# A change to a kernel

A Trainium2 kernel in raw Bass for eight cores. Each change is traced through the code before it is run; then its result is given, and at the end why.

## The inputs

From the reference program:

~~~python
kernel_name = 'mk_seq_preln_d2_jaxref_1024_bb2b7e'
~~~

The reference program's inputs, by name, type and shape, before any split over the cores:

~~~text
L0_attn_x: float32 [8, 2048, 1024]
L0_attn_Wz: float32 [1024, 1024]
L0_attn_bz: float32 [1024]
L0_attn_Wh: float32 [1024, 1024]
L0_attn_bh: float32 [1024]
L0_attn_gamma: float32 [1024]
L0_attn_beta: float32 [1024]
L0_ffn_W_fc: float32 [4096, 1024]
L0_ffn_b_fc: float32 [4096]
L0_ffn_A_fc: float32 [16, 1024]
L0_ffn_B_fc: float32 [4096, 16]
L0_ffn_W_proj: float32 [1024, 4096]
L0_ffn_b_proj: float32 [1024]
L0_ffn_A_proj: float32 [16, 4096]
L0_ffn_B_proj: float32 [1024, 16]
L1_attn_time_decay: float32 [1024]
L1_attn_time_first: float32 [1024]
L1_attn_time_mix_k: float32 [1, 1, 1024]
L1_attn_time_mix_v: float32 [1, 1, 1024]
L1_attn_time_mix_r: float32 [1, 1, 1024]
L1_attn_Wk: float32 [1024, 1024]
L1_attn_Wv: float32 [1024, 1024]
L1_attn_Wr: float32 [1024, 1024]
L1_attn_Wo: float32 [1024, 1024]
L1_ffn_weight: float32 [1024, 1024]
L1_ffn_aux_weight1: float32 [1024, 1024]
L1_ffn_aux_weight2: float32 [1024, 1024]
L1_ffn_bias: float32 [1024]
~~~

## The kernel

This version passes the check below. Parts that the changes do not touch are left out, as marked.

~~~python
import numpy as np
import concourse.bass as bass
import concourse.mybir as mybir
from concourse.bass_utils import run_bass_kernel_spmd
F32 = mybir.dt.float32
BF16 = mybir.dt.bfloat16
AF = mybir.ActivationFunctionType
OP = mybir.AluOpType
AX = mybir.AxisListType
P = 128
D = 1024
KT = 8
N = 512
NT = 4
T = N * NT
LN_EPS = 1e-5
MAGIC = 12582912.0
R_LOW = 40.0
KB = 1024
STEPS = 14
LNEXP = "natural_log_exp_and_others"
SIGM = "sigmoid_and_others"
GELU = "gelu_and_others"
NO = (0,) * STEPS
HALF = (slice(0, 4), slice(4, 8))
LN1_AT = {0: {0: range(0, 4), 1: range(4, 8)}, 1: {3: range(0, 4), 4: range(4, 8)}, 2: {4: range(0, 4), 5: range(4, 8)}}
ROW1_AT = {0: 1, 1: 4, 2: 5}
HS_LATE = {6: range(0, 4), 7: range(4, 7)}
HS_SOON = {3: range(0, 2), 4: range(2, 4), 5: range(4, 5), 6: range(5, 6), 7: range(6, 7)}
HS_AT = {0: HS_SOON, 1: HS_LATE, 2: HS_LATE, 3: HS_SOON}
COMP = {1: (4, 4, 4, 4, 0, 0, 0, 0, 4, 4, 4, 4, 0, 0)}
FILL = {0: (1, 1, 1, 2, 2, 2, 2, 2, 3, 2, 2, 2, 1, 1), 1: (3, 3, 3, 2, 2, 2, 3, 2, 3, 2, 2, 3, 2, 2),
        2: (2, 2, 2, 0, 0, 0, 0, 0, 0, 0, 0, 0, 0, 0)}
QUANT = {1: (0, 0, 0, 0, 0, 0, 0, 0, 0, 0, 0, 0, 2, 2), 2: (1, 1, 1, 2, 2, 2, 2, 2, 3, 2, 2, 2, 2, 2),
         3: (2, 2, 2, 2, 2, 2, 2, 2, 3, 2, 2, 2, 2, 2)}
FFCAP = {2: (1, 1, 1, 1, 1, 1, 2, 2, 3, 2, 2, 2, 2, 2), 3: (1, 1, 1, 1, 1, 1, 2, 2, 3, 2, 2, 2, 2, 2)}
POST_Q, POST_F = 2, 3
def group(i):
    hf, r = divmod(i, 24)
    if r < 16:
        return "fc", hf, 16 * hf + r, 8 * hf + r // 4
    return "pr", hf, r - 16, 8 * hf + 4 + (r - 16) // 2
def plan():
    quant, ff, n, i, step = {}, {}, 0, 0, 0
# ... lines 45 to 48 left out
        before = i
# ... lines 50 to 59 left out
def max_of(c):
    w, r = divmod(c, 32)
    return (r // 16) * 8 + 4 * w + (r % 16) // 4, r % 4
def quant_buf(n):
    return n % 2 if n < Q_EARLY else (n - Q_EARLY) % 4
Q_EARLY = 18
PAIR_ORDER = [("l", 0), ("l", 1), ("h", 0), ("x", 0), ("l", 2), ("h", 1), ("x", 1), ("l", 3), ("h", 2), ("x", 2),
              ("h", 3), ("x", 3)]
class Ev:
    def __init__(self, nc, name, by, known):
        self.sem = nc.alloc_semaphore(name)
        self.by = by
        self.known = known
        self.count = {}
        self.total = 0
    def mark(self, *key):
        self.total += self.by
        self.count[key] = self.total
        return self.sem
    def at(self, *key):
        return self.sem, (self.known[key] if self.known is not None else self.by)
    def end(self):
        return self.sem, (max(self.known.values()) if self.known is not None else self.by)
class Gate:
    def __init__(self, e):
        self.e = e
        self.met = {}
    def wait_ge(self, sem, val):
        if self.met.get(sem.name, 0) < val:
            self.e.wait_ge(sem, val)
            self.met[sem.name] = val
class Ring:
    def __init__(self, banks):
        self.free = [(b, None) for b in banks]
        self.bank = {}
    def take(self, *key):
        b, before = self.free.pop(0)
        self.bank[key] = b
        return b, before
    def give(self, *key):
        self.free.append((self.bank[key], key))
def program(nc, known):
    def din(name, shape, dt=F32):
        return nc.dram_tensor(name, shape, dt, kind="ExternalInput").ap()
    def dint(name, shape):
        return nc.dram_tensor(name, shape, BF16, kind="Internal").ap()
    XT = din("XT", [P, NT, KT, N])
    WZ = din("WZ", [P, KT, D])
    WH = din("WH", [P, KT, D])
    WQ = din("WQ", [16, P, 4 * D])
    LORI = din("LORI", [P, 4 * D])
    KVR = din("KVR", [8, P, 3 * D])
    WO = din("WO", [2, P, 4 * D])
# ... lines 113 to 115 left out
    SMI = din("SMI", [P, 128])
    QD = dint("QD", [16, P, 4 * D])
    KVRD = dint("KVRD", [8, P, 3 * D])
    WOD = dint("WOD", [2, P, 4 * D])
    WCD = dint("WCD", [2, P, KT, N])
    XND = dint("XND", [NT, P, KT, N])
    YT = nc.dram_tensor("YT", [P, NT, KT, N], F32, kind="ExternalOutput").ap()
    base = 4224
    def at(name, off, shape, dt):
        return nc.alloc_sbuf_tensor_at(name, shape, dt, offset=base + off)
    oW, oH, oXB, oXF = 64 * KB, 96 * KB + 64, 112 * KB + 64, 128 * KB + 64
    oQS, oFP, oHM, oLO = 136 * KB + 64, 144 * KB + 64, 168 * KB + 64, 184 * KB + 64
    oSC = 192 * KB + 64
    oMU, oMV, oCS = oSC + 16512, oSC + 20608, oSC + 24704
    X = [at("X%d" % t, t * 16 * KB, [P, KT, N], F32) for t in range(NT)]
    MB = [at("MB%d" % i, (48 + 4 * i) * KB, [P, D], F32) for i in range(4)]
    WZb = at("WZB", oW, [P, KT, D], BF16)
    WHb = at("WHB", oW + 16 * KB, [P, KT, D], BF16)
    H = at("H", oH, [P, KT, N], F32)
    XB = [at("XB%d" % i, oXB + 8 * KB * i, [P, KT, N], BF16) for i in range(2)]
    A1b = at("A1B", oQS, [P, KT, D], BF16)
    W1b = at("W1B", oQS, [P, KT, D], BF16)
    A2b = at("A2B", oFP + 8 * KB, [P, KT, D], BF16)
    WCe = at("WCE", oFP + 8 * KB, [P, KT, D], BF16)
    PPb = at("PPB", oHM, [P, KT, D], BF16)
    CG = [at("CG%d" % i, oSC + 4 * KB * i, [P, N], F32) for i in range(2)]
    SG = [at("SG%d" % i, oSC + 4 * KB * i + 2 * KB, [P, N], F32) for i in range(2)]
    TMP = at("TMP", oSC + 8 * KB, [P, 2, N], F32)
    LOR = at("LOR", oLO, [P, 4 * D], BF16)
    QB = [at("QB%d" % i, o, [P, D], F32) for i, o in enumerate((oQS, oQS + 4 * KB, oSC + 8 * KB, oMU))]
    SQT = at("SQT", oMV + 2 * KB, [P, N], F32)
    XF = at("XF", oXF, [P, KT, N], BF16)
    FP = [at("FP%d" % i, oFP + 8 * KB * i, [P, 4 * D], BF16) for i in range(3)]
    HM = at("HM", oHM, [P, 16, N], BF16)
    LW = [at("LW%d" % i, oW + 8 * KB * i, [P, 4 * D], BF16) for i in range(3)]
    XN = [at("XN%d" % i, oW + 24 * KB + 2080 * i, [P, N + 4], F32) for i in range(2)]
    DX = [at("DX%d" % i, oW + 24 * KB + 4160 + 2 * KB * i, [P, N], F32) for i in range(2)]
    XM = [at("XK", oH, [P, KT, N], BF16), at("XV", oH + 8 * KB, [P, KT, N], BF16), at("XR", oXB, [P, KT, N], BF16)]
    RWb = at("RW", oXB + 8 * KB, [P, KT, N], BF16)
    NUM = [at("NUM%d" % i, oQS + 2 * KB * i, [P, N], F32) for i in range(4)]
    DEN = [at("DEN%d" % i, oLO + 2 * KB * i, [P, N], F32) for i in range(4)]
    HX = [at("HX%d" % i, o, [P, 4, N], F32) for i, o in enumerate((oQS, oLO))]
    EK = [at("EK%d" % i, oSC + 2 * KB * i, [P, N], F32) for i in range(2)]
    ER = [at("ER%d" % i, oSC + 4 * KB + 2 * KB * i, [P, N], F32) for i in range(2)]
    ALF = at("ALF", oSC + 8 * KB, [P, N + 8], F32)
    BET = at("BET", oSC + 8 * KB + 2112, [P, N + 8], F32)
    SQC = [at("SQC%d" % i, o, [P, N], BF16) for i, o in enumerate((oSC + 12416, oSC + 14464, oMV))]
    SQQ = [at("SQQ%d" % i, o + KB, [P, N], BF16) for i, o in enumerate((oSC + 12416, oSC + 14464, oMV))]
    MU = [at("MU%d" % i, o, [P, N], F32) for i, o in enumerate((oMU, oMV))]
    RS = [at("RS%d" % i, o + 2 * KB, [P, N], F32) for i, o in enumerate((oMU, oMV))]
    ONES = at("ONES", oCS, [P, P], BF16)
    ONE1 = at("ONE1", oCS + 256, [1, P], F32)
    SM = at("SM", oCS + 768, [P, 128], F32)
    DR = at("DR", oCS + 1280, [P, 32], F32)
    MX = at("MX", oCS + 1408, [P, 40], F32)
    QS = at("QS", oCS + 1568, [P, 16], F32)
    CAR = at("CAR", oCS + 1632, [P, 64], F32)
    PS = nc.alloc_psum_tensor("PS", [P, 8 * N], F32)
    evs = {}
    def ev(name, by=1):
        evs[name] = Ev(nc, name, by, None if known is None else known[name])
        return evs[name]
    def bc(ap2, k):
        return ap2.unsqueeze(1).broadcast_to([P, k, N])
    def ps(b):
        return PS[:, b * N:(b + 1) * N]
    te, ve, se, ge, sy = nc.tensor, nc.vector, nc.scalar, nc.gpsimd, nc.sync
    tw, vw, sw, gw, yw = Gate(te), Gate(ve), Gate(se), Gate(ge), Gate(sy)
    XIN = {(t, h): ev("xin%d%d" % (t, h), 16) for t in range(NT) for h in range(2)}
    SMD = ev("sm_in", 16)
    WZD = [ev("wz_in%d" % h, 16) for h in range(2)]
    WHD = [ev("wh_in%d" % h, 16) for h in range(2)]
    A1D, A2D, W1D = ev("a1_in", 16), ev("a2_in", 16), ev("w1_in", 16)
    LORD, WCO = ev("lor_in", 16), ev("wc_out", 16)
    KVRC, WOC = ev("kvr_cast", 16), ev("wo_cast", 16)
    MBD = [ev("max_in%d" % i, 16) for i in range(4)]
    QBD = [ev("quant_in%d" % i, 16) for i in range(4)]
    QDO = [ev("quant_out%d" % i, 16) for i in range(3)]
    XNO = [ev("x2n_out%d" % i, 16) for i in range(2)]
    XFD = ev("x2n_in", 16)
    FPD = [ev("ffn_w_in%d" % i, 16) for i in range(3)]
    LWD = [ev("l1_w_in%d" % i, 16) for i in range(3)]
    YOUT = {(t, h): ev("y_out%d%d" % (t, h), 16) for t in range(NT) for h in range(2)}
    CONST, DR1 = ev("const"), ev("dr1")
    RED, MXALL, QSC = ev("reduced"), ev("max_all"), ev("scale")
    G_, U_, SC = ev("gate_g"), ev("gate_u"), ev("scan_h")
    CARH = ev("carry_h")
    VAR = ev("var")
    HSUB, HMUL, X1 = ev("h_sub"), ev("h_mul"), ev("x1")
    XSUB, XH = ev("x1_sub"), ev("x1_hat")
    QR, QW = ev("quant_round"), ev("quant_w")
    X2 = ev("x2")
    MIXC, MIX = ev("mix_chain"), ev("mix_out")
    KMX, KVM, ALFI, SCA, SCB = ev("k_max"), ev("kv_mul"), ev("scan_init"), ev("scan_a"), ev("scan_b")
    N1, D1, CARC, D2 = ev("num1"), ev("den1"), ev("carry_ab"), ev("den2")
    X3, L4S, X4, YO = ev("x3"), ev("ln4_sub"), ev("x4"), ev("y_sum")
    DR2 = ev("dr2")
    SQ = ev("stat_in")
    ROWA, ROWL, ROW = ev("row_sq"), ev("row_ln"), ev("row_rs")
    GC, GS = ev("gate_c"), ev("gate_s")
    CE = ev("comp_out")
    LSC = ev("lora_scaled")
    HMD = ev("hm")
    XB_ = ev("x_bias")
    EKD, CF, ERL, ERD = ev("ek"), ev("carry_f"), ev("r_low"), ev("er")
    DLN, DRC, TNH = ev("den_ln"), ev("den_rec"), ev("tanh")
    SQG = ev("stat_sq_pool")
    XNS, XN1, YS = ev("ln1_sub"), ev("xn"), ev("y_in")
    MXC = ev("max_one")
    RW = ev("rwkv")
    PST = ev("stat_mm")
    PZ, PH = ev("z_mm"), ev("h_mm")
    PC, PL, PSC = ev("comp_mm"), ev("lora_mm"), ev("scale_mm")
    PFC, PPR = ev("fc_mm"), ev("pr_mm")
    PK, PV, PR_ = ev("k_mm"), ev("v_mm"), ev("r_mm")
    PWO, PLA = ev("wo_mm"), ev("last_mm")
    L, F = Ring((0, 1, 2, 3)), Ring((6, 7))
    emptied = {"z": GC, "h": G_, "comp": CE, "lora": QW, "scale": QSC, "fc": HMD, "pr": X2,
               "k": EKD, "v": KVM, "r": ERL, "wo": X3, "last": YO, "mean": ROWA, "sq": VAR}
    quant_at, ff_at, post = plan()
    stream = {}
    def xin_ready(t, kk):
        return XIN[t, kk // 4].at()
    def fc_chunk(t, f):
        c = f // 4
        return 16 * t + 8 * (c // 4) + c % 4
    def pr_chunk(t, hf, m):
        return 16 * t + 8 * hf + 4 + m // 2
    def ffn_w_used(g):
        t, j = divmod(g, 16)
        hf, i = divmod(j, 8)
        return PFC.at(t, 16 * hf + 4 * i + 3) if i < 4 else PPR.at(t, hf, 2 * (i - 4) + 1)
    def l1_w_used(n):
        v, i = divmod(n, 12)
        return PR_.at(v, i) if i < 8 else (PWO if i < 10 else PLA).at(v, 3 if i % 2 == 0 else 7)
    def pe():
        sq = [0, 3]
        turn = [None]
        def bank(ring, kind, *key):
            b, before = ring.take(kind, *key)
            if before is not None:
                tw.wait_ge(*emptied[before[0]].at(*before[1:]))
            return ps(b)
        def stat(kind, t, kk, pool_sq=False):
            i = sq[0] % sq[1]
            sq[0] += 1
            if kk == 0:
                tw.wait_ge(*CONST.at())
                if kind in ("l3", "l4"):
                    bank(L, "mean", kind, t)
                    bank(L, "sq", kind, t)
                elif (kind, t) != PAIR_ORDER[0]:
                    bk, bt = PAIR_ORDER[PAIR_ORDER.index((kind, t)) - 1]
                    if bk == "h":
                        tw.wait_ge(*HMUL.at(bt, KT - 1))
                    elif bk == "x":
                        tw.wait_ge(*XH.at(bt, 1))
                    elif bt == 0:
                        tw.wait_ge(*XH.at("ln1", 1))
                    else:
                        tw.wait_ge(*ROWA.at("l", bt))
                        tw.wait_ge(*VAR.at("l", bt))
            bs, bq = stat_banks(kind, t)
            tw.wait_ge(*SQ.at(kind, t, kk))
            if pool_sq:
                tw.wait_ge(*SQG.at(kk))
            te.matmul(bs, ONES[:], SQC[i][:], start=(kk == 0), stop=(kk == KT - 1))
            te.matmul(bq, ONES[:], SQQ[i][:], start=(kk == 0), stop=(kk == KT - 1)).then_inc(PST.mark(kind, t, kk), 1)
            if kind in ("l3", "l4") and kk == KT - 1:
                L.give("mean", kind, t)
                L.give("sq", kind, t)
        def gate(t, m):
            ms = slice(m * P, (m + 1) * P)
            tw.wait_ge(*WZD[m // 4].at())
            b = bank(L, "z", t, m)
            for kk in range(KT):
                if t == 0:
                    tw.wait_ge(*XH.at("ln1", kk // 4))
                else:
                    tw.wait_ge(*XN1.at(t, kk // 2))
                ins = te.matmul(b, WZb[:, kk, ms], XB[t % 2][:, kk, :], start=(kk == 0), stop=(kk == KT - 1))
            ins.then_inc(PZ.mark(t, m), 1)
            tw.wait_ge(*WHD[m // 4].at())
            b = bank(L, "h", t, m)
            for kk in range(KT):
                ins = te.matmul(b, WHb[:, kk, ms], XB[t % 2][:, kk, :], start=(kk == 0), stop=(kk == KT - 1))
            ins.then_inc(PH.mark(t, m), 1)
            L.give("z", t, m)
            L.give("h", t, m)
        def comp(i):
# ... lines 306 to 319 left out
            F.give("comp", i)
        def scale(w):
            tw.wait_ge(*MXC.at(w))
            b = bank(F, "scale", w)
            te.matmul(b[:, 0:1], ONE1[:], MX[0:1, 33:34], start=True, stop=True).then_inc(PSC.mark(w), 1)
            F.give("scale", w)
        def lora(n):
            j, u = divmod(n, 4)
            hf, i = divmod(j, 8)
            if i < 4:
                c = 4 * hf + i
                tw.wait_ge(*LSC.at("fc"))
                rows = slice(32 * (c // 2), 32 * (c // 2) + 16)
                b0 = D + (c % 2) * N
# ... lines 334 to 338 left out
            else:
                tw.wait_ge(*LSC.at("pr"))
                b0 = 3 * D + (i - 4) * 256
                for h in range(2):
# ... lines 343 to 351 left out
        def ffn_w(g):
            tw.wait_ge(*(QW.at(4 * g + 3, 1) if g < 16 else FPD[g % 3].at(g)))
            return FP[g % 3]
        def fc(t, f):
            g = fc_chunk(t, f)
            w = ffn_w(g)[:].rearrange("p (k c) -> p k c", k=KT)
            fs = slice((f % 4) * P, (f % 4) * P + P)
            tw.wait_ge(*(XH.at(0, 1) if t == 0 else XFD.at(t)))
            b = bank(F, "fc", t, f)
            for kk in range(KT):
                ins = te.matmul(b, w[:, kk, fs], XF[:, kk, :], start=(kk == 0), stop=(kk == KT - 1))
            ins.then_inc(PFC.mark(t, f), 1)
            F.give("fc", t, f)
            if f % 4 == 3:
                give_back(g)
            if f == 31 and t + 1 < NT:
                stream[turn[0]].append(("xf", t + 1))
        def pr(t, hf, m):
            g = pr_chunk(t, hf, m)
            w = ffn_w(g)[:].rearrange("p (k c) -> p k c", k=16)
            os_ = slice((m % 2) * P, (m % 2) * P + P)
            b = bank(F, "pr", t, hf, m)
            for kk in range(16):
                tw.wait_ge(*HMD.at(t, 16 * hf + kk))
                ins = te.matmul(b, w[:, kk, os_], HM[:, kk, :], start=(kk == 0), stop=(kk == 15))
            ins.then_inc(PPR.mark(t, hf, m), 1)
            F.give("pr", t, hf, m)
            if m % 2 == 1:
                give_back(g)
        def give_back(g):
            if 16 <= g + 3 < 16 * NT:
                stream[turn[0]].append(("fp", g + 3))
        def l1_w(n):
            tw.wait_ge(*LWD[n % 3].at(n))
            return LW[n % 3]
        def l1_give(n):
            if n + 3 < 12 * NT:
                stream[turn[0]].append(("l1", n + 3))
        def kvr(v, m):
            n = 12 * v + m
            w = l1_w(n)[:, 0:3 * D].rearrange("p (k c) -> p k c", k=KT)
            tw.wait_ge(*MIX.at(v, KT - 1, 2))
            for j, (done, kind) in enumerate(((PK, "k"), (PV, "v"), (PR_, "r"))):
                b = bank(L, kind, v, m)
                for kk in range(KT):
                    ins = te.matmul(b, w[:, kk, j * P:(j + 1) * P], XM[j][:, kk, :], start=(kk == 0), stop=(kk == KT - 1))
                ins.then_inc(done.mark(v, m), 1)
            for kind in "krv":
                L.give(kind, v, m)
            l1_give(n)
        def wo(v, m):
            n = 12 * v + 8 + m // 4
            w = l1_w(n)[:].rearrange("p (k c) -> p k c", k=KT)
            b = bank(L, "wo", v, m)
            for kk in range(KT):
                tw.wait_ge(*RW.at(v, kk))
                ins = te.matmul(b, w[:, kk, (m % 4) * P:(m % 4) * P + P], RWb[:, kk, :], start=(kk == 0), stop=(kk == KT - 1))
            ins.then_inc(PWO.mark(v, m), 1)
            L.give("wo", v, m)
            if m % 4 == 3:
                l1_give(n)
        def last(v, m):
            n = 12 * v + 10 + m // 4
            w = l1_w(n)[:].rearrange("p (k c) -> p k c", k=KT)
            b = bank(L, "last", v, m)
            for kk in range(KT):
                tw.wait_ge(*X4.at(v, kk // 4))
                ins = te.matmul(b, w[:, kk, (m % 4) * P:(m % 4) * P + P], RWb[:, kk, :], start=(kk == 0), stop=(kk == KT - 1))
            ins.then_inc(PLA.mark(v, m), 1)
            L.give("last", v, m)
            if m % 4 == 3:
                l1_give(n)
# ... lines 424 to 427 left out
        for t in range(NT + 1):
            for s in range(STEPS if t < NT else post):
# ... lines 430 to 450 left out
                if ended:
                    scale(ended.pop())
                for _ in range(COMP.get(t, NO)[s] if t < NT else 0):
                    comp(ncomp)
                    ncomp += 1
                for _ in range(FILL.get(t, NO)[s] if t < NT else 0):
                    nfill += 1
                    if nfill in (32, 64):
                        ended.append("fc" if nfill == 32 else "pr")
                for n in quant_at[t, s]:
                    lora(n)
                for i in ff_at[t, s]:
                    kind, hf, num, _ = group(i)
                    if kind == "fc":
                        fc(0, num)
                    else:
                        pr(0, hf, num)
                        if hf == 1 and num >= 2:
                            stat("l3", 0, num - 2)
                if (t, s) == (3, 6):
                    stream[t, s] += [("l1", 0), ("l1", 1), ("l1", 2)]
        for t in range(1, NT + 1):
# ... lines 473 to 475 left out
            def fcs(a, b):
                for f in range(a, b):
                    if t < NT:
                        fc(t, f)
            def prs(hf, a, b):
                for m in range(a, b):
                    if t < NT:
                        pr(t, hf, m)
                        if hf == 1 and m >= 2:
                            stat("l3", t, m - 2)
# ... lines 486 to 506 left out
    def bank_of(kind, *key):
        ring = F if kind in ("comp", "scale", "lora", "fc", "pr") else L
        return ps(ring.bank[(kind,) + key])
    def stat_banks(kind, t):
        if kind in ("l3", "l4"):
            return bank_of("mean", kind, t), bank_of("sq", kind, t)
        return ps(4), ps(5)
    def dve():
# ... lines 515 to 518 left out
        vw.wait_ge(*SMD.at())
        ve.tensor_scalar(DR[:, 0:8], SM[:, 0:8], -1.0, None, OP.mult).then_inc(DR1.mark("neg"), 1)
        ve.tensor_scalar(DR[:, 8:16], SM[:, 8:16], 0.5, None, OP.add).then_inc(DR1.mark(), 1)
        def var_rows(kind, t):
            bs, bq = stat_banks(kind, t)
            vw.wait_ge(*PST.at(kind, t, KT - 1))
            vw.wait_ge(*ROWA.at(kind, t))
            if kind in ("h", "x") or (kind, t) == ("l", 0):
                ve.tensor_sub(bq, bq, SQT[:]).then_inc(VAR.mark(kind, t), 1)
            else:
                rs = RS[1 if kind == "l4" else 0]
                ve.tensor_sub(rs[:], bq, rs[:]).then_inc(VAR.mark(kind, t), 1)
        def gate(t, m):
            i = m % 2
            vw.wait_ge(*PH.at(t, m))
            vw.wait_ge(*GS.at(t, m))
            vw.wait_ge(*DR1.at())
            bh = bank_of("h", t, m)
            ve.scalar_tensor_tensor(SG[i][:], bh, DR[:, 8 + m:9 + m], SG[i][:], OP.add, OP.max).then_inc(G_.mark(t, m), 1)
            vw.wait_ge(*G_.at(t, m))
            vw.wait_ge(*GC.at(t, m))
            ve.scalar_tensor_tensor(SG[i][:], CG[i][:], 1.0, SG[i][:], OP.subtract, OP.mult).then_inc(U_.mark(t, m), 1)
            vw.wait_ge(*U_.at(t, m))
            if t > 0:
                vw.wait_ge(*CARH.at(t - 1))
                vw.wait_ge(*XH.at(t - 1, 1))
            init = 0.0 if t == 0 else CAR[:, m:m + 1]
            ve.tensor_tensor_scan(H[:, m, :], CG[i][:], SG[i][:], init, OP.mult, OP.subtract).then_inc(SC.mark(t, m), 1)
        def h_sub(t):
            bs, _ = stat_banks("h", t)
            vw.wait_ge(*CARH.at(t))
            for i, hs in enumerate(HALF):
                ve.tensor_sub(H[:, hs, :], H[:, hs, :], bc(bs, 4)).then_inc(HSUB.mark(t, i), 1)
        def h_scale(t):
            _, bq = stat_banks("h", t)
            vw.wait_ge(*HSUB.at(t, 1))
            vw.wait_ge(*ROW.at("h", t))
            for m in range(KT):
                ve.scalar_tensor_tensor(H[:, m, :], H[:, m, :], SM[:, 16 + m:17 + m], bq, OP.mult, OP.mult).then_inc(HMUL.mark(t, m), 1)
        def h_add(t):
            vw.wait_ge(*HMUL.at(t, KT - 1))
            for m in range(KT):
                vw.wait_ge(*YS.at(t, m // 2))
                ve.scalar_tensor_tensor(X[t][:, m, :], H[:, m, :], SM[:, 24 + m:25 + m], X[t][:, m, :],
                                        OP.add, OP.add).then_inc(X1.mark(t, m), 1)
        def x1_sub(t):
            bs, _ = stat_banks("x", t)
            vw.wait_ge(*PST.at("x", t, KT - 1))
            vw.wait_ge(*X1.at(t, KT - 1))
            for i, hs in enumerate(HALF):
                ve.tensor_sub(H[:, hs, :], X[t][:, hs, :], bc(bs, 4)).then_inc(XSUB.mark(t, i), 1)
        def x1_scale(t):
            _, bq = stat_banks("x", t)
            vw.wait_ge(*XSUB.at(t, 1))
            vw.wait_ge(*ROW.at("x", t))
            vw.wait_ge(*PH.at(t, KT - 1))
            out = XF if t == 0 else XB[t % 2]
            for i, hs in enumerate(HALF):
                ve.tensor_mul(out[:, hs, :], H[:, hs, :], bc(bq, 4)).then_inc(XH.mark(t, i), 1)
        def reduce(c):
            vw.wait_ge(*MBD[c % 4].at(c))
            vw.wait_ge(*CONST.at())
            col = c % 32
            if c == 32:
                vw.wait_ge(*MXALL.at("fc"))
            ve.tensor_reduce(MX[:, col:col + 1], MB[c % 4][:], AX.X, OP.max, apply_absolute_value=True).then_inc(RED.mark(c), 1)
            if col == 31:
                vw.wait_ge(*RED.at(c))
                if c == 63:
                    vw.wait_ge(*MXC.at("fc"))
                ve.tensor_reduce(MX[:, 32:33], MX[:, 0:32], AX.X, OP.max).then_inc(MXALL.mark("fc" if c == 31 else "pr"), 1)
        def scale_end(w):
            o = 0 if w == "fc" else 4
            b = bank_of("scale", w)
            vw.wait_ge(*PSC.at(w))
            ve.tensor_scalar(QS[:, o:o + 1], b[:, 0:1], 1.0 / 127.0, None, OP.mult).then_inc(QSC.mark(w), 1)
            vw.wait_ge(*QSC.at(w))
            ve.reciprocal(QS[:, o + 1:o + 2], QS[:, o:o + 1]).then_inc(QSC.mark(w, "inv"), 1)
            vw.wait_ge(*QSC.at(w, "inv"))
            ve.tensor_scalar(QS[:, o + 2:o + 3], QS[:, o + 1:o + 2], 2.0, None, OP.mult).then_inc(QSC.mark(w, "inv2"), 1)
        def quant(n):
            j, u = divmod(n, 4)
            w = "fc" if j % 8 < 4 else "pr"
            o = 0 if w == "fc" else 4
            b = quant_buf(n)
            q = QB[b]
            vw.wait_ge(*QBD[b].at(n))
            vw.wait_ge(*QSC.at(w, "inv2"))
            ve.tensor_scalar(q[:], q[:], QS[:, o + 1:o + 2], MAGIC, OP.mult, OP.add).then_inc(QR.mark(n), 1)
            vw.wait_ge(*QR.at(n))
            if u == 0:
                if j < 3:
                    vw.wait_ge(*WCO.at(1))
                else:
                    vw.wait_ge(*ffn_w_used(j - 3))
                    vw.wait_ge(*QDO[j % 3].at(j - 3))
            for h in range(2):
                vw.wait_ge(*PL.at(n, h))
                ve.scalar_tensor_tensor(FP[j % 3][:, u * D + h * N:u * D + (h + 1) * N], q[:, h * N:(h + 1) * N], MAGIC,
                                        bank_of("lora", n, h), OP.subtract, OP.add).then_inc(QW.mark(n, h), 1)
        def pr_add(t, hf, m):
            vw.wait_ge(*PPR.at(t, hf, m))
            if hf == 0:
                vw.wait_ge(*XB_.at(t, m))
            else:
                vw.wait_ge(*X2.at(t, 0, m))
            ve.scalar_tensor_tensor(X[t][:, m, :], bank_of("pr", t, hf, m), QS[:, 4:5], X[t][:, m, :],
                                    OP.mult, OP.add).then_inc(X2.mark(t, hf, m), 1)
        def mix(v, ks):
            mu, rs = MU[0], RS[0]
            vw.wait_ge(*ROW.at("l3", v))
            if v == 0:
                vw.wait_ge(*PH.at(3, KT - 1))
                vw.wait_ge(*XH.at(3, 1))
                vw.wait_ge(*XNO[0].at(2))
            else:
                vw.wait_ge(*PR_.at(v - 1, KT - 1))
            for kk in ks:
                i = kk % 2
                xn, dx = XN[i], DX[i]
                if (v, kk) >= (0, 2):
                    vw.wait_ge(*MIX.at(*((v, kk - 2) if kk >= 2 else (v - 1, kk + 6)), 2))
                vw.wait_ge(*X2.at(v, 1, kk))
                ve.tensor_sub(xn[:, 1:N + 1], X[v][:, kk, :], mu[:]).then_inc(MIXC.mark(v, kk, "sub"), 1)
                ve.tensor_copy(xn[:, 0:1], CAR[:, 8 + kk:9 + kk]).then_inc(MIXC.mark(v, kk, "first"), 1)
                vw.wait_ge(*MIXC.at(v, kk, "sub"))
                ve.tensor_mul(xn[:, 1:N + 1], xn[:, 1:N + 1], rs[:]).then_inc(MIXC.mark(v, kk, "mul"), 1)
                vw.wait_ge(*MIXC.at(v, kk, "mul"))
                ve.tensor_sub(dx[:], xn[:, 1:N + 1], xn[:, 0:N]).then_inc(MIXC.mark(v, kk, "dx"), 1)
                ve.tensor_copy(CAR[:, 8 + kk:9 + kk], xn[:, N:N + 1]).then_inc(MIXC.mark(v, kk, "keep"), 1)
                vw.wait_ge(*MIXC.at(v, kk, "dx"))
                for j in range(3):
                    ve.scalar_tensor_tensor(XM[j][:, kk, :], dx[:], SM[:, 64 + 8 * j + kk:65 + 8 * j + kk],
                                            xn[:, 0:N], OP.mult, OP.add).then_inc(MIX.mark(v, kk, j), 1)
        def k_max(v, m):
            nmx, nmo = CAR[:, 16 + m:17 + m], CAR[:, 24 + m:25 + m]
            bk = bank_of("k", v, m)
            vw.wait_ge(*PK.at(v, m))
            if v == 0:
                ve.tensor_reduce(nmx, bk, AX.X, OP.max, negate=True).then_inc(KMX.mark(v, m), 1)
            else:
                ve.tensor_copy(nmo, nmx).then_inc(KMX.mark(v, m, "old"), 1)
                ve.tensor_reduce(CAR[:, 32 + m:33 + m], bk, AX.X, OP.max, negate=True).then_inc(KMX.mark(v, m, "new"), 1)
                vw.wait_ge(*KMX.at(v, m, "new"))
                ve.tensor_tensor(nmx, nmo, CAR[:, 32 + m:33 + m], OP.min).then_inc(KMX.mark(v, m), 1)
        def wkv(v, m):
            i, n4 = m % 2, m % 4
            bv = bank_of("v", v, m)
            num, den = NUM[n4], DEN[n4]
            vw.wait_ge(*EKD.at(v, m))
            vw.wait_ge(*PV.at(v, m))
            if m >= 4:
                vw.wait_ge(*RW.at(v, m - 4))
            elif v > 0:
                vw.wait_ge(*X4.at(v - 1, 1))
            else:
                vw.wait_ge(*QW.at(63, 1))
                vw.wait_ge(*PL.at(63, 1))
            ve.tensor_mul(num[:], EK[i][:], bv).then_inc(KVM.mark(v, m), 1)
            ca, cb = CAR[:, 48 + m:49 + m], CAR[:, 56 + m:57 + m]
            if v > 0:
                vw.wait_ge(*CF.at(v, m))
                fa = CAR[:, 40 + m:41 + m]
                ve.tensor_mul(ALF[:, 0:1], ca, fa).then_inc(ALFI.mark(v, m, "a"), 1)
                ve.tensor_mul(BET[:, 0:1], cb, fa).then_inc(ALFI.mark(v, m), 1)
            else:
                ve.memset(ALF[:, 0:1], 0.0).then_inc(ALFI.mark(v, m, "a"), 1)
                ve.memset(BET[:, 0:1], 0.0).then_inc(ALFI.mark(v, m), 1)
            ew = DR[:, 24 + m:25 + m].to_broadcast([P, N])
# ... lines 688 to 690 left out
            vw.wait_ge(*DR2.at())
            ve.tensor_tensor_scan(ALF[:, 1:N + 1], ew, num[:], ALF[:, 0:1], OP.mult, OP.add).then_inc(SCA.mark(v, m), 1)
            ve.tensor_tensor_scan(BET[:, 1:N + 1], ew, EK[i][:], BET[:, 0:1], OP.mult, OP.add).then_inc(SCB.mark(v, m), 1)
            vw.wait_ge(*SCA.at(v, m))
            ve.scalar_tensor_tensor(num[:], num[:], eu, ALF[:, 0:N], OP.mult, OP.add).then_inc(N1.mark(v, m), 1)
            ve.tensor_copy(ca, ALF[:, N:N + 1]).then_inc(CARC.mark(v, m, "a"), 1)
            vw.wait_ge(*SCB.at(v, m))
            ve.scalar_tensor_tensor(den[:], EK[i][:], eu, BET[:, 0:N], OP.mult, OP.add).then_inc(D1.mark(v, m), 1)
            ve.tensor_copy(cb, BET[:, N:N + 1]).then_inc(CARC.mark(v, m), 1)
            vw.wait_ge(*D1.at(v, m))
            vw.wait_ge(*ERD.at(v, m))
            vw.wait_ge(*CARC.at(v, m))
            ve.scalar_tensor_tensor(den[:], ER[i][:], 1.0, den[:], OP.add, OP.mult).then_inc(D2.mark(v, m), 1)
        def wo_add(v):
            for m in range(KT):
                vw.wait_ge(*PWO.at(v, m))
                vw.wait_ge(*X2.at(v, 1, m))
                ve.tensor_add(X[v][:, m, :], X[v][:, m, :], bank_of("wo", v, m)).then_inc(X3.mark(v, m), 1)
        def ln4_norm(v):
            mu, rs = MU[1], RS[1]
            vw.wait_ge(*PWO.at(v, KT - 1))
            vw.wait_ge(*RW.at(v, KT - 1))
            vw.wait_ge(*X3.at(v, KT - 1))
            vw.wait_ge(*ROWA.at("l4", v, "mu"))
            for hf, hs in enumerate(HALF):
                ve.tensor_sub(HX[hf][:], X[v][:, hs, :], bc(mu[:], 4)).then_inc(L4S.mark(v, hf), 1)
            vw.wait_ge(*ROW.at("l4", v))
            for hf, hs in enumerate(HALF):
                vw.wait_ge(*L4S.at(v, hf))
                ve.tensor_mul(RWb[:, hs, :], HX[hf][:], bc(rs[:], 4)).then_inc(X4.mark(v, hf), 1)
        def last(v):
            vw.wait_ge(*L4S.at(v, 1))
            for m in range(KT):
                vw.wait_ge(*TNH.at(v, m))
                ve.tensor_add(X[v][:, m, :], X[v][:, m, :], bank_of("last", v, m)).then_inc(YO.mark(v, m), 1)
# ... lines 726 to 737 left out
        for t in range(NT + 1):
            for s in range(STEPS if t < NT else post):
                quants = list(quant_at[t, s])
                fills = range(nfill, nfill + (FILL.get(t, NO)[s] if t < NT else 0))
                nfill += len(fills)
# ... lines 743 to 757 left out
                for c in fills:
                    reduce(c)
                    if c % 32 == 31:
                        ended.append("fc" if c == 31 else "pr")
                for n in quants:
                    quant(n)
# ... lines 764 to 769 left out
                for i in ff_at[t, s]:
                    kind, hf, num, _ = group(i)
                    if kind == "pr":
                        pr_add(0, hf, num)
        for t in range(1, NT + 1):
            v = t - 1
            def pr_adds(hf, a, b):
                for m in range(a, b):
                    if t < NT:
                        pr_add(t, hf, m)
# ... lines 780 to 794 left out
            var_rows("l4", v)
            ln4_norm(v)
            last(v)
            pr_adds(1, 0, 8)
    def act():
        table = [None]
        def act_set(name):
            if table[0] != name:
                se.preload_act_table_set(name)
                table[0] = name
        slots = [None, None, None]
        sq = [0, 3]
        sqt = [None]
        def stat(kind, t, kk, src, pool_sq=False):
            i = sq[0] % sq[1]
            sq[0] += 1
            if slots[i] is not None:
                sw.wait_ge(*PST.at(*slots[i]))
            slots[i] = (kind, t, kk)
            if pool_sq:
                se.activation(SQC[i][:], src, AF.Copy).then_inc(SQ.mark(kind, t, kk), 1)
            else:
                se.activation(SQC[i][:], src, AF.Copy).then_inc(SQ.mark(kind, t, kk, "copy"), 1)
                se.activation(SQQ[i][:], src, AF.Square).then_inc(SQ.mark(kind, t, kk), 1)
        def row_a(kind, t):
            bs, bq = stat_banks(kind, t)
            sw.wait_ge(*PST.at(kind, t, KT - 1))
            if kind in ("h", "x") or (kind, t) == ("l", 0):
                if sqt[0] is not None:
                    sw.wait_ge(*VAR.at(*sqt[0]))
                sqt[0] = (kind, t)
                se.activation(SQT[:], bs, AF.Square).then_inc(ROWA.mark(kind, t), 1)
            else:
                c = 1 if kind == "l4" else 0
                if kind == "l" and t > 1:
                    sw.wait_ge(*XN1.at(t - 1, 3))
                elif kind == "l3" and t == 0:
                    sw.wait_ge(*QW.at(63, 1))
                elif kind == "l3":
                    sw.wait_ge(*MIX.at(t - 1, KT - 1, 2))
                elif kind == "l4" and t == 0:
                    sw.wait_ge(*VAR.at(*sqt[0]))
                    sw.wait_ge(*PST.at("x", 3, KT - 1))
                elif kind == "l4":
                    sw.wait_ge(*X4.at(t - 1, 1))
                se.activation(MU[c][:], bs, AF.Copy).then_inc(ROWA.mark(kind, t, "mu"), 1)
                se.activation(RS[c][:], bs, AF.Square).then_inc(ROWA.mark(kind, t), 1)
        def row_b(kind, t):
            act_set(LNEXP)
            if kind in ("h", "x") or (kind, t) == ("l", 0):
                rs = stat_banks(kind, t)[1]
            else:
                rs = RS[1 if kind == "l4" else 0][:]
            sw.wait_ge(*VAR.at(kind, t))
            se.activation(rs, rs, AF.Ln, bias=SM[:, 120:121]).then_inc(ROWL.mark(kind, t), 1)
            sw.wait_ge(*ROWL.at(kind, t))
            se.activation(rs, rs, AF.Exp, scale=-0.5).then_inc(ROW.mark(kind, t), 1)
        def gate(t, m):
            i = m % 2
            act_set(SIGM)
            sw.wait_ge(*PZ.at(t, m))
            sw.wait_ge(*DR1.at())
            if (t, m) >= (0, 2):
                sw.wait_ge(*SC.at(*((t, m - 2) if m >= 2 else (t - 1, m + 6))))
            se.activation(CG[i][:], bank_of("z", t, m), AF.Sigmoid, bias=DR[:, m:m + 1], scale=-1.0).then_inc(GC.mark(t, m), 1)
            sw.wait_ge(*PH.at(t, m))
            se.activation(SG[i][:], bank_of("h", t, m), AF.Sigmoid, bias=SM[:, 8 + m:9 + m]).then_inc(GS.mark(t, m), 1)
        def comp(i):
            r, h = (i % 16) // 2, i % 2
            dst = PPb if i < 16 else WCe
            sw.wait_ge(*PC.at(i))
            if i >= 16:
                sw.wait_ge(*PC.at(15))
            se.activation(dst[:, r, h * N:(h + 1) * N], bank_of("comp", i), AF.Copy).then_inc(CE.mark(i), 1)
        def lora_scale(w):
            c0 = D if w == "fc" else 3 * D
            sw.wait_ge(*LORD.at())
            sw.wait_ge(*QSC.at(w, "inv2"))
            o = 0 if w == "fc" else 4
            se.activation(LOR[:, c0:c0 + D], LOR[:, c0:c0 + D], AF.Copy, scale=QS[:, o + 2:o + 3]).then_inc(LSC.mark(w), 1)
        def add_b(t):
            sw.wait_ge(*XSUB.at(t, 1))
            for k in range(KT):
                se.activation(X[t][:, k, :], X[t][:, k, :], AF.Identity, bias=SM[:, 32 + k:33 + k]).then_inc(XB_.mark(t, k), 1)
        def gelu(t, f):
            act_set(GELU)
            sw.wait_ge(*PFC.at(t, f))
            sw.wait_ge(*QSC.at("fc", "inv2"))
            if f >= 16:
                sw.wait_ge(*PPR.at(t, 0, KT - 1))
            elif t > 0:
                sw.wait_ge(*PPR.at(t - 1, 1, KT - 1))
            else:
                sw.wait_ge(*PC.at(31))
            se.activation(HM[:, f % 16, :], bank_of("fc", t, f), AF.Gelu, bias=SM[:, 88 + f:89 + f],
                          scale=QS[:, 0:1]).then_inc(HMD.mark(t, f), 1)
        def stat_x2(t, kk):
            sw.wait_ge(*X2.at(t, 1, kk))
            stat("l3", t, kk, X[t][:, kk, :])
        sw.wait_ge(*SMD.at())
        act_set(LNEXP)
        se.activation(DR[:, 16:24], SM[:, 56:64], AF.Exp).then_inc(DR2.mark("eu"), 1)
        se.activation(DR[:, 24:32], SM[:, 48:56], AF.Exp).then_inc(DR2.mark("ed"), 1)
        sw.wait_ge(*DR2.at("ed"))
        se.activation(DR[:, 24:32], DR[:, 24:32], AF.Exp, scale=-1.0).then_inc(DR2.mark(), 1)
        for kk in range(KT):
            sw.wait_ge(*xin_ready(0, kk))
            stat("l", 0, kk, X[0][:, kk, :], kk % 2 == 0)
        row_a("l", 0)
        row_b("l", 0)
        gate(0, 0)
        ncomp = 0
        for t in range(NT + 1):
            for s in range(STEPS if t < NT else post):
                if t == NT and s == 0:
                    sq[:] = [0, 2]
                if t < NT and s < 7:
                    gate(t, s + 1)
                if t < NT and s == 8:
                    sw.wait_ge(*SC.at(t, 7))
                    stat("h", t, 7, H[:, 7, :])
                    row_a("h", t)
                    row_b("h", t)
                if t < NT and s == 10:
                    for kk in range(KT):
                        sw.wait_ge(*X1.at(t, kk))
                        stat("x", t, kk, X[t][:, kk, :])
                    row_a("x", t)
                if t < NT and s == 11:
                    row_b("x", t)
                if t + 1 < NT and s == 12:
                    gate(t + 1, 0)
                for kk in LN1_AT.get(t, {}).get(s, ()):
                    sw.wait_ge(*xin_ready(t + 1, kk))
                    stat("l", t + 1, kk, X[t + 1][:, kk, :])
                if ROW1_AT.get(t) == s:
                    row_a("l", t + 1)
                    row_b("l", t + 1)
                if t < NT:
                    for kk in HS_AT[t].get(s, ()):
                        sw.wait_ge(*SC.at(t, kk))
                        stat("h", t, kk, H[:, kk, :])
                if t < NT and s == 13:
                    add_b(t)
                for _ in range(COMP.get(t, NO)[s] if t < NT else 0):
                    comp(ncomp)
                    ncomp += 1
                for n in quant_at[t, s]:
                    if n in (0, 16):
                        lora_scale("fc" if n == 0 else "pr")
                for i in ff_at[t, s]:
                    kind, hf, num, _ = group(i)
                    if kind == "fc":
                        gelu(0, num)
                    elif hf == 1 and num >= 2:
                        stat_x2(0, num - 2)
        def kvr(v, m):
            i = m % 2
            nmx, nmo = CAR[:, 16 + m:17 + m], CAR[:, 24 + m:25 + m]
            act_set(LNEXP)
            sw.wait_ge(*KMX.at(v, m))
            if (v, m) >= (0, 2):
                sw.wait_ge(*D1.at(*((v, m - 2) if m >= 2 else (v - 1, m + 6))))
            elif v == 0:
                sw.wait_ge(*SC.at(3, KT - 1))
            se.activation(EK[i][:], bank_of("k", v, m), AF.Exp, bias=nmx).then_inc(EKD.mark(v, m), 1)
            if v > 0:
                se.activation(CAR[:, 40 + m:41 + m], nmo, AF.Exp, scale=-1.0, bias=nmx).then_inc(CF.mark(v, m), 1)
            sw.wait_ge(*PR_.at(v, m))
            if (v, m) >= (0, 2):
                sw.wait_ge(*D2.at(*((v, m - 2) if m >= 2 else (v - 1, m + 6))))
            se.activation(ER[i][:], bank_of("r", v, m), AF.Relu, bias=SM[:, 122:123]).then_inc(ERL.mark(v, m), 1)
            sw.wait_ge(*ERL.at(v, m))
            se.activation(ER[i][:], ER[i][:], AF.Exp, scale=-1.0, bias=SM[:, 122:123]).then_inc(ERD.mark(v, m), 1)
        def recip(v, m):
            den = DEN[m % 4]
            sw.wait_ge(*D2.at(v, m))
            se.activation(den[:], den[:], AF.Ln).then_inc(DLN.mark(v, m), 1)
            sw.wait_ge(*DLN.at(v, m))
            se.activation(den[:], den[:], AF.Exp, scale=-1.0).then_inc(DRC.mark(v, m), 1)
        for t in range(1, NT + 1):
            v = t - 1
            def gelus(a, b):
                for f in range(a, b):
                    if t < NT:
                        gelu(t, f)
            stat_x2(v, 6)
            stat_x2(v, 7)
            row_a("l3", v)
            row_b("l3", v)
            gelus(0, 16)
            for m in range(KT):
                kvr(v, m)
                if m >= 1:
                    recip(v, m - 1)
            recip(v, KT - 1)
            gelus(16, 20)
            for kk in range(KT):
                sw.wait_ge(*X3.at(v, kk))
                stat("l4", v, kk, X[v][:, kk, :])
            row_a("l4", v)
            row_b("l4", v)
            gelus(20, 32)
            act_set(GELU)
            for m in range(KT):
                b = bank_of("last", v, m)
                sw.wait_ge(*PLA.at(v, m))
                se.activation(b, b, AF.Tanh, bias=SM[:, 40 + m:41 + m]).then_inc(TNH.mark(v, m), 1)
            if t < NT:
                for kk in range(6):
                    stat_x2(t, kk)
    def pool():
        def cast(e, out, in_):
            ge.dma_start(out=out, in_=in_, max_dma_last_dim=8192).then_inc(e.mark(), 16)
        def max_one(w):
            gw.wait_ge(*MXALL.at(w))
            if w == "pr":
                gw.wait_ge(*PSC.at("fc"))
            ge.tensor_reduce(MX[0:1, 33:34], MX[:, 32:33], AX.C, OP.max).then_inc(MXC.mark(w), 1)
        def ln1(n):
            out = XB[n % 2]
# ... lines 1016 to 1047 left out
        for t in range(NT):
            for s in range(STEPS):
# ... lines 1050 to 1060 left out
                for _ in range(FILL.get(t, NO)[s]):
                    nfill += 1
                    if nfill in (32, 64):
                        max_one("fc" if nfill == 32 else "pr")
                if (t, s) == (2, 6):
                    cast(KVRC, KVRD, KVR)
# ... lines 1067 to 1079 left out
    def sp():
        def x_half(t, h):
            sy.dma_start(out=X[t][:, 4 * h:4 * h + 4, :], in_=XT[:, t, 4 * h:4 * h + 4, :]).then_inc(XIN[t, h].mark(), 16)
        def max_load(c):
            j, u = max_of(c)
            if c >= 4:
                yw.wait_ge(*RED.at(c - 4))
            sy.dma_start(out=MB[c % 4][:], in_=WQ[j, :, u * D:(u + 1) * D]).then_inc(MBD[c % 4].mark(c), 16)
        def quant_load(n):
            j, u = divmod(n, 4)
            b = quant_buf(n)
            before = [p for p in range(n) if quant_buf(p) == b]
            if before:
                yw.wait_ge(*QW.at(before[-1], 1))
            elif b < 2:
                yw.wait_ge(*PC.at(31))
            else:
                yw.wait_ge(*XN1.at(3, 3))
            sy.dma_start(out=QB[b][:], in_=WQ[j, :, u * D:(u + 1) * D]).then_inc(QBD[b].mark(n), 16)
        def quant_store(j):
            yw.wait_ge(*QW.at(4 * j + 3, 1))
            sy.dma_start(out=QD[j], in_=FP[j % 3][:]).then_inc(QDO[j % 3].mark(j), 16)
        def x2n_store(t):
            yw.wait_ge(*XH.at(t, 1))
            sy.dma_start(out=XND[t], in_=XB[t % 2][:]).then_inc(XNO[t % 2].mark(t), 16)
        def x2n_load(t):
            yw.wait_ge(*PFC.at(t - 1, 31))
            yw.wait_ge(*XNO[t % 2].at(t))
            sy.dma_start(out=XF[:], in_=XND[t]).then_inc(XFD.mark(t), 16)
        def ffn_load(g):
            yw.wait_ge(*ffn_w_used(g - 3))
            if g - 3 < 16:
                yw.wait_ge(*QDO[g % 3].at(g - 3))
            if g < 32:
                yw.wait_ge(*QDO[(g - 16) % 3].at(g - 16))
            sy.dma_start(out=FP[g % 3][:], in_=QD[g % 16]).then_inc(FPD[g % 3].mark(g), 16)
        def l1_load(n):
            v, i = divmod(n, 12)
            if n >= 3:
                yw.wait_ge(*l1_w_used(n - 3))
            else:
                yw.wait_ge(*PH.at(3, KT - 1))
            out, src = LW[n % 3], (KVRD[i] if i < 8 else WOD[i - 8] if i < 10 else WCD[i - 10].rearrange("p k c -> p (k c)"))
            yw.wait_ge(*(KVRC.at() if i < 8 else WOC.at() if i < 10 else WCO.at(1)))
            sy.dma_start(out=out[:, 0:3 * D if i < 8 else 4 * D], in_=src).then_inc(LWD[n % 3].mark(n), 16)
        def stream_loads(step):
            for kind, n in stream[step]:
                if kind == "fp":
                    ffn_load(n)
                elif kind == "l1":
                    l1_load(n)
                else:
                    x2n_load(n)
        x_half(0, 0)
        sy.dma_start(out=SM[:], in_=SMI).then_inc(SMD.mark(), 16)
        x_half(0, 1)
        yw.wait_ge(*WZD[0].at())
# ... lines 1137 to 1142 left out
        for t in range(NT + 1):
            for s in range(STEPS if t < NT else post):
# ... lines 1145 to 1164 left out
                if t < NT and t > 0 and s == 12:
                    x2n_store(t)
                for n in quant_at[t, s]:
                    if n % 4 == 3:
                        quant_store(n // 4)
# ... lines 1170 to 1187 left out
def new_bass():
    return bass.Bass("TRN2", target_bir_lowering=False, dynamic_dma_scratch_size=4096)
def build():
    known = program(new_bass(), None)
    nc = new_bass()
    assert program(nc, known) == known
    return nc
def _prep_shared(inputs):
    f = np.float32
    c = np.ascontiguousarray
    def lhs(w):
        return c(np.asarray(w, f).reshape(KT, P, -1).transpose(1, 0, 2))
    def col(v, n):
        return np.asarray(v, f).reshape(n, P).T
# ... lines 1202 to 1214 left out
    sm[:, 120] = LN_EPS
    sm[:, 121] = MAGIC
    sm[:, 122] = R_LOW
    wfc = np.asarray(inputs["L0_ffn_W_fc"], f).T.reshape(KT, P, 8, 512).transpose(2, 1, 0, 3).reshape(8, P, 4 * D)
# ... lines 1219 to 1235 left out
    return dict(
        WZ=lhs(inputs["L0_attn_Wz"]),
        WH=lhs(inputs["L0_attn_Wh"]),
        WQ=c(wq),
        LORI=lor,
        KVR=c(kvr),
        WO=c(wo),
# ... lines 1243 to 1245 left out
        SMI=sm,
# ... lines 1247 to 1262 left out
~~~

## The check

Each version is built for the chip and then run in the instruction-level simulator with its race detector on. The run must end, and the outputs must be finite and agree with the reference within bounds. A version can fail by a data race, a semaphore race, a deadlock, NaN or inf, wrong values, a read of memory that it has not written, or a refusal by the build. The simulator fills memory that was never written with NaN and refuses most reads of bytes that still belong to an earlier tile.

## Change 1, to the kernel above

~~~diff
--- before.py
+++ after.py
@@ -203,7 +203,7 @@
     VAR = ev("var")
     HSUB, HMUL, X1 = ev("h_sub"), ev("h_mul"), ev("x1")
     XSUB, XH = ev("x1_sub"), ev("x1_hat")
-    QR, QW = ev("quant_round"), ev("quant_w")
+    QW = ev("quant_w")
     X2 = ev("x2")
     MIXC, MIX = ev("mix_chain"), ev("mix_out")
     KMX, KVM, ALFI, SCA, SCB = ev("k_max"), ev("kv_mul"), ev("scan_init"), ev("scan_a"), ev("scan_b")
@@ -215,6 +215,7 @@
     GC, GS = ev("gate_c"), ev("gate_s")
     CE = ev("comp_out")
     LSC = ev("lora_scaled")
+    QR = ev("quant_round")
     HMD = ev("hm")
     XB_ = ev("x_bias")
     EKD, CF, ERL, ERD = ev("ek"), ev("carry_f"), ev("r_low"), ev("er")
@@ -598,13 +599,7 @@
             ve.tensor_scalar(QS[:, o + 2:o + 3], QS[:, o + 1:o + 2], 2.0, None, OP.mult).then_inc(QSC.mark(w, "inv2"), 1)
         def quant(n):
             j, u = divmod(n, 4)
-            w = "fc" if j % 8 < 4 else "pr"
-            o = 0 if w == "fc" else 4
-            b = quant_buf(n)
-            q = QB[b]
-            vw.wait_ge(*QBD[b].at(n))
-            vw.wait_ge(*QSC.at(w, "inv2"))
-            ve.tensor_scalar(q[:], q[:], QS[:, o + 1:o + 2], MAGIC, OP.mult, OP.add).then_inc(QR.mark(n), 1)
+            q = QB[quant_buf(n)]
             vw.wait_ge(*QR.at(n))
             if u == 0:
                 if j < 3:
@@ -872,6 +867,13 @@
             sw.wait_ge(*QSC.at(w, "inv2"))
             o = 0 if w == "fc" else 4
             se.activation(LOR[:, c0:c0 + D], LOR[:, c0:c0 + D], AF.Copy, scale=QS[:, o + 2:o + 3]).then_inc(LSC.mark(w), 1)
+        def quant_round(n):
+            j, b = n // 4, quant_buf(n)
+            w, o = ("fc", 0) if j % 8 < 4 else ("pr", 4)
+            q = QB[b]
+            sw.wait_ge(*QBD[b].at(n))
+            sw.wait_ge(*QSC.at(w, "inv2"))
+            se.activation(q[:], q[:], AF.Identity, scale=QS[:, o + 1:o + 2], bias=SM[:, 121:122]).then_inc(QR.mark(n), 1)
         def add_b(t):
             sw.wait_ge(*XSUB.at(t, 1))
             for k in range(KT):
@@ -908,6 +910,8 @@
             for s in range(STEPS if t < NT else post):
                 if t == NT and s == 0:
                     sq[:] = [0, 2]
+                for n in quant_at[t, s]:
+                    quant_round(n)
                 if t < NT and s < 7:
                     gate(t, s + 1)
                 if t < NT and s == 8:
~~~

### Trace

1. The diff, hunk by hunk.
 - `QR, QW = ev(...)` becomes `QW = ev("quant_w")`. The semaphore `quant_round` moves down the list.
 - `QR = ev("quant_round")` is added beside the ScalarE events.
 - DVE `quant(n)` loses the waits on `QBD[b].at(n)` and `QSC.at(w, "inv2")` and the `tensor_scalar` on `q`. It keeps `vw.wait_ge(*QR.at(n))`.
 - ACT gains `quant_round(n)`: the same two waits, then an in-place `activation(q[:], q[:], AF.Identity, scale=QS[...], bias=SM[:, 121:122])` that marks QR.
 - ACT's step loop calls `quant_round(n)` for all `quant_at[t, s]` at the head of the step, ahead of `gate`, the "h" and "x" statistics, `lora_scale` and `gelu`.

2. Names and counts. QR is still created once and marked once per n, now by ACT in order of n. DVE waits on `known[(n,)]`, as before. Every increment comes from one engine, so no wait can be met by a foreign increment.

3. Operands. `q` is [P, D] fp32 in SBUF, and the scale and bias are [P, 1] fp32 in SBUF. The Trainium skill's ScalarE page gives ACTIVATE as `func(scale * in + bias)` with per-partition pointer operands for both. Column 121 is written by `sm[:, 121] = MAGIC` and loaded by the `SMI` DMA. ACT waits on `SMD.at()` before its first activation. QS columns 1 and 5 are written by `reciprocal`, and "inv2" is marked after "inv", so the new wait covers them.

4. Does the value change? The old op multiplied, then added MAGIC. The ACT affine is a fused multiply-add with one rounding. The sum still snaps to an integer near 1.5·2^23, and ties differ at most rarely. Identity is listed with a budget of 1 ulp, and one ulp at MAGIC is one quantum. Since the input becomes exactly representable after the affine, no large shift is suggested; the Trainium skill does not say more on Identity's exactness here.

5. Data order on QB. The load of n into `QB[b]` waits for `QW.at(before[-1], 1)`, and DVE's QW write follows QR, so the chain is DMA, QBD, ACT, QR, DVE, QW, next DMA. Removing QBD from DVE leaves DVE ordered through QR. DVE also reads `QS[:, 4:5]` in `pr_add`. That column is written by DVE itself, and PPR follows lora work that waits on LSC, which waits on "inv2". No race remains there.

6. Which n falls in which step? Part of `plan` is left out, so the QUANT table is read as counts per step. t=1: step 12 has 0,1 and step 13 has 2,3. t=2 with (1,1,1,2,2,2,2,2,3,...): steps 0 to 2 have 4, 5, 6; step 3 has 7,8; step 4 has 9,10; step 5 has 11,12; step 6 has 13,14; step 7 has 15,16; step 8 has 17,18,19. t=3 begins at 30, and its step 8 has at most 46,47,48.

7. First trip, (1,12): rounds 0 and 1 use buffers 0 and 1, whose loads wait on PC(31). ACT needs nothing of its own from the same step. `lora_scale("fc")` follows later in that step, and rounding 0 does not need LSC. This trip runs.

8. (1,13): round 2 uses buffer 0. Its load waits for QW(0,1), so DVE must finish quant(0) of the previous step. That needs PL(0) and LSC("fc"), both issued in step (1,12). ACT has passed them already. Closed. The same reasoning holds for a step with two numbers: each needs the QW of n-2, from an earlier step.

9. Does n=16 wait on something behind it? The FILL sums are 24 for t=0 and 34 for t=1, then 2,2,2, giving 64 at (2,2). The scale for "pr" is therefore launched well before (2,7). `quant_round(16)` precedes `lora_scale("pr")` but needs only QSC and its load, which step 8 covers. Closed.

10. (2,8), the step with three: `quant_buf` gives 17 → 1, 18 → 0, and 19 → (19-18) % 4 = 1. Numbers 17 and 19 share buffer 1 within one step. The load of 19 runs `before[-1]` = 17, so `yw.wait_ge(*QW.at(17, 1))`. ACT's `quant_round(19)` waits for that load at the head of step 8. Can quant(17) finish while ACT stands there?

11. quant(17) on DVE needs `PL.at(17, h)`, the PE's `lora(17)`. In the PE loop the lora calls follow a left-out block (lines 430 to 450). The "h" statistics matmuls of that loop do not appear in its printed part, so they belong to that block. `stat("h", 2, 7)` waits for `SQ.at("h", 2, 7)`, which ACT marks under `if t < NT and s == 8`, after its three `quant_round` calls. The ACT line `row_a("h", t)` in step 8 then waits for PST("h", t, 7), which pairs with a PE step 8 issue.

12. With that pairing the cycle is: ACT at `quant_round(19)` waits QBD[1] for 19; SP waits QW(17,1); DVE waits PL(17,0); PE stands at `stat("h", 2, 7)` waiting for SQ; ACT would mark SQ only after `quant_round(19)`. Compute queues are in order, so nothing breaks it. DVE can close a second loop: `var_rows("h", 2)` waits for ROWA("h", 2), also behind `quant_round(19)` on ACT, and the printed `quant` loop follows the left-out DVE block.

13. Could the old code meet this? Formerly the wait for load 19 stood on DVE after its own quant(17), and ACT reached the "h" rows freely. The change is what puts the wait ahead of them.

14. Other possible triples: (3,8) holds at most 46,47,48, buffers (n-18) % 4 = 0, 1, 2, all distinct, each needing QW of n-4 from an earlier step. The post steps also use distinct buffers.

15. Weighing: values, operands and buffer order hold. The one serious finding is step (2,8), where ACT waits for a buffer that DVE can free only after work queued behind ACT's wait. It does not depend on timing. The left-out PE and DVE lines leave some doubt about the exact step of the "h" statistics, but the printed ACT order makes step 8 the natural place. The forecast is a deadlock.

Verdict before the run: it deadlocks (chance of passing: 23 in 100).

### Result

The version deadlocked.

~~~text
DeadlockException: Deadlock detected!
simulate(): machine quiescent with 5 timeline(s) still parked — deadlock:
  Core 0: PE waits for ACT, ACT waits for SP, SP waits for DVE, DVE waits for PE.
  Core 0: PE is stuck at I-1248 (EventSemaphore, just before kernel.py:283): stat_in (Sem181) is 138 and must be >= 140. ACT I-8750 (Activation, kernel.py:812) would add 1, but comes 4 instructions after I-8746, where ACT is stuck; 177 more instructions would add to it.
  Core 0: ACT is stuck at I-8746 (EventSemaphore, just before kernel.py:876): quant_in1 (Sem125) is 144 and must be >= 160. SP I-10421 (DMACopy, kernel.py:1102) would add 16, but comes 1 instruction after I-10420, where SP is stuck; 11 more instructions would add to it.
  Core 0: SP is stuck at I-10420 (EventSemaphore, just before kernel.py:1102): quant_w (Sem163) is 34 and must be >= 36. DVE I-6206 (TensorScalarPtr, kernel.py:612) would add 1, but comes 1 instruction after I-6205, where DVE is stuck; 93 more instructions would add to it.
  Core 0: DVE is stuck at I-6205 (EventSemaphore, just before kernel.py:612): lora_mm (Sem209) is 34 and must be >= 35. PE I-1253 (Matmult, kernel.py:349) would add 1, but comes 5 instructions after I-1248, where PE is stuck; 93 more instructions would add to it.
  Core 0: PL is stuck at I-10122 (EventSemaphore, just before kernel.py:1080): den_rec (Sem197) is 0 and must be >= 1. ACT I-9150 (Activation, kernel.py:978) would add 1, but comes 404 instructions after I-8746, where ACT is stuck; 31 more instructions would add to it.
~~~

## Trying a fix

Steps 10 to 12 found this loop: `quant_in1` at 144 lacks load 19, `quant_w` 36 is QW(17,1), `lora_mm` 35 is PL(17,0), and `stat_in` 140 is `stat("h", 2, 7)`. Only round 19 must follow that statistic, yet precede `row_b`, since DVE reached quant(17) before `var_rows("h", 2)`.

~~~diff
--- before.py
+++ after.py
@@ -911,6 +911,8 @@
                 if t == NT and s == 0:
                     sq[:] = [0, 2]
+                late = [n for n in quant_at[t, s] if any(p < n and quant_buf(p) == quant_buf(n) for p in quant_at[t, s])]
                 for n in quant_at[t, s]:
-                    quant_round(n)
+                    if n not in late:
+                        quant_round(n)
                 if t < NT and s < 7:
                     gate(t, s + 1)
@@ -918,4 +920,7 @@
                     sw.wait_ge(*SC.at(t, 7))
                     stat("h", t, 7, H[:, 7, :])
+                for n in late:
+                    quant_round(n)
+                if t < NT and s == 8:
                     row_a("h", t)
                     row_b("h", t)
~~~

Rounds 17 and 18 stay at the head; ACT then supplies the last "h" statistic, PE runs lora(17), DVE frees buffer 1, and round 19 runs before ACT needs VAR. QR counts keep their order. The remaining risk is a second loop in left-out DVE or Pool lines, such as load 20 waiting on XN1(3,3), or a value difference from Identity. Later buffer reuse lies four numbers back, so a pass is likely. Chance of passing: 81 in 100.

The patched version passed the check.

The run confirms that with round 19 moved the program ends and its outputs stay within bounds; it was not run on a chip. The patch cures the fault. It gives up only round 19's place ahead of `stat("h", 2, 7)`; 17, 18 and the move to ACT stay. That round 19 must also precede `row_b` rests on left-out DVE lines: the message shows only that DVE reached `quant(17)` before `var_rows("h", 2)`, not where `quant(19)` stands, and no version with round 19 after `row_b` was run. The two hunks need each other. Beyond the counts printed, that no other step has a `late` number rests on the partly left-out `plan`.

## Why change 1 failed

The rule comes from the code and the message: a semaphore cycle across in-order queues. A wait moved to another queue must not stand ahead of a mark that its own producer chain needs, nor behind a wait that its consumer satisfies only later. Before change 1 the load wait stood on DVE, after its own `quant(17)`. A chip would hang too: the Trainium skill's page "Debugging Trainium Hangs" names unsatisfiable semaphore waits.

The trace in hindsight. Steps 10 to 12 decided it. Step 12 is false in one part: "DVE can close a second loop". DVE was already inside `quant(17)` while `ROWA("h", 2)` was still unmarked, so no such wait stood ahead of it. Step 8 is too general in "each needs the QW of n-2": by `quant_load` that holds only up to 19, since the loads of 20 and 21 wait for `XN1.at(3, 3)` and later ones for the QW of n-4; the verdict does not rest on it. Steps 11 and 12 rested on left-out PE lines; the message confirms that the wait for the last ("h", 2) statistic precedes lora 17. Step 6 rested on the partly left-out `plan`; the message's counts confirm it at 17 and 19. On step 4's doubt about Identity's exactness, the patched version shows only that the outputs agree within the bounds in the simulator.

To carry over. When a producer step moves to another engine's queue, list what that engine marks later in the same step, and check whether the moved wait's producer chain needs one of those later marks in any trip, as it does here where one step reuses a buffer.
